# A change to a kernel

A Trainium2 kernel in Tile for eight cores. Each change is traced through the code before it is run; then its result is given, and at the end why.

## The inputs

From the reference program:

~~~python
kernel_name = 'mk_perceiver_d1_seqx_r4_394631'
~~~

The reference program's inputs, by name, type and shape, before any split over the cores:

~~~text
x: bfloat16 [128, 32, 256]
ctx_768: bfloat16 [128, 257, 192]
L0_xattn_Wq: bfloat16 [256, 512]
L0_xattn_Wk: bfloat16 [192, 512]
L0_xattn_Wv: bfloat16 [192, 512]
L0_xattn_Wo: bfloat16 [512, 256]
L0_xattn_bo: bfloat16 [256]
L0_attn_ln_g: bfloat16 [256]
L0_attn_ln_b: bfloat16 [256]
L0_attn_Wx: bfloat16 [256, 256]
L0_attn_Ww: bfloat16 [256, 256]
L0_attn_bw: bfloat16 [256]
L0_attn_Wk: bfloat16 [256, 256]
L0_attn_Wv: bfloat16 [256, 256]
L0_attn_Wr: bfloat16 [256, 256]
L0_attn_Wo: bfloat16 [256, 256]
L0_ffn_U1: bfloat16 [256, 64]
L0_ffn_V1: bfloat16 [64, 1024]
L0_ffn_b1: bfloat16 [1024]
L0_ffn_U2: bfloat16 [1024, 64]
L0_ffn_V2: bfloat16 [64, 256]
L0_ffn_b2: bfloat16 [256]
~~~

## The kernel

This version passes the check below.

~~~python
import numpy as np
import ml_dtypes
import concourse.bass as bass
from concourse import mybir
from concourse.libnrt import PhysicalAddress, get_dma_mask_from_physical, logical_to_physical_core_id
BF = mybir.dt.bfloat16
F32 = mybir.dt.float32
U32 = mybir.dt.uint32
AF = mybir.ActivationFunctionType
OP = mybir.AluOpType
EPS = 1e-5
LIM = 40.0
def input_shard_spec():
    s = ("core_a", "core_b", "hbm")
    return {"x": (s, None, None), "ctx_768": (s, None, None)}
def _consts():
    ident = np.eye(128)
    mr = np.zeros((128, 256))
    mk = np.zeros((128, 256))
    sel = np.zeros((128, 256))
    for b in range(4):
        o = 32 * b
        for i in range(16):
            t = 16 + i
            c = b * 16 + i
            mr[o + 16:o + t + 1, c] = -1
            sel[o + t, c] = -1
            mk[o + i + 1:o + 16, c] = -1
        for k in range(2):
            m = 8 + 16 * k
            for i in range(8):
                c = 64 + b * 16 + k * 8 + i
                mr[o + m:o + m + i + 1, c] = -1
                sel[o + m + i, c] = -1
                s = m - 8 + i
                mk[o + s + 1:o + m, c] = -1
        for t in range(32):
            m = (t // 8) * 8 + 4
            c = 128 + b * 32 + t
            sel[o + t, c] = -1
            if t >= m:
                mr[o + m:o + t + 1, c] = -1
                mk[o + m:o + t + 1, c] = 1
            else:
                mr[o + t + 1:o + m, c] = 1
                mk[o + t + 1:o + m, c] = -1
    big = np.concatenate([mr, mk, sel], axis=1)
    selz = np.zeros((128, 8, 64))
    maskl = np.zeros((128, 4, 32))
    maskv = np.zeros((128, 8))
    for h in range(8):
        selz[64, h] = 1
        for b in range(4):
            selz[96 + h * 4 + b, h] = 1
            maskl[96 + h * 4 + b, b] = 1
            for g in range(4):
                maskv[g * 32 + h * 4 + b, h] = 1
    maskk = np.zeros((128, 4, 8, 4))
    for t in range(4):
        for half in range(2):
            maskk[64 * half:64 * half + 64, t, 2 * t + half, :] = 1
    e0 = np.zeros((128, 128))
    e0[0] = 1
    allc = np.concatenate([ident, big, selz.reshape(128, 512), maskl.reshape(128, 128), maskv,
                           maskk.reshape(128, 128), e0], axis=1).astype(ml_dtypes.bfloat16)
    dm = np.zeros((128, 2, 32), np.float32)
    for b in range(4):
        for s in range(32):
            for t in range(s, (s // 8) * 8 + 8):
                dm[32 * b + s, :, t] = 1
    ind = np.zeros((128, 4, 2, 128))
    es = np.zeros((128, 4, 32))
    for p in range(128):
        h4, si = p // 32, p % 32
        es[p, :, si] = 1
        for b in range(4):
            for hh in range(2):
                ind[p, b, hh, 96 + (4 * hh + h4) * 4 + b] = 1
    safe = np.concatenate([ind.reshape(128, 1024), es.reshape(128, 128)], axis=1).astype(ml_dtypes.bfloat16)
    return allc, dm.reshape(128, 64), safe
def kernel(tc, ins, outs):
    nc = tc.nc
    out = outs[0]
    allc_np, dm_np, safe_np = _consts()
    allc_d = nc.inline_tensor(allc_np, name="allc_tbl")
    dm_d = nc.inline_tensor(dm_np, name="dm_tbl")
    safe_d = nc.inline_tensor(safe_np, name="safe_tbl")
    NCC = allc_np.shape[1]
    with tc.sbuf_pool(name="w", bufs=1) as wp, tc.sbuf_pool(name="a", bufs=2) as ap, \
            tc.psum_pool(name="ps", bufs=1) as pp:
        V, S, G, T = nc.vector, nc.scalar, nc.gpsimd, nc.tensor
        def W(shape, dt, name):
            return wp.tile(shape, dt, name=name)
        def MM(shape, dt, name, tag="ma"):
            return pp.tile(shape, dt, name=name, tag=tag, bufs=2)
        S.preload_act_table_set("natural_log_exp_and_others")
        x_sb = W([128, 4, 256], BF, "x_sb")
        xd = ins["x"][:, :, :].flatten_outer_dims().rearrange("(g p) d -> p g d", p=128)
        ident = W([128, 128], BF, "ident")
        wk = W([128, 2, 512], BF, "wk")
        wq = W([128, 2, 512], BF, "wq")
        nc.sync.dma_start(out=x_sb[:, 0], in_=xd[:, 0])
        nc.scalar.dma_start(out=ident[:], in_=allc_d[:, 0:128])
        nc.sync.dma_start(out=wq[:], in_=ins["L0_xattn_Wq"][:, :].rearrange("(k p) c -> p k c", p=128))
        nc.scalar.dma_start(out=wk[:, 0, :], in_=ins["L0_xattn_Wk"][0:128, :])
        nc.scalar.dma_start(out=wk[0:64, 1, :], in_=ins["L0_xattn_Wk"][128:192, :])
        ctx = W([128, 16, 2, 256], BF, "ctx")
        cd = ins["ctx_768"]
        q2 = W([128, 16, 8, 32], BF, "q2")
        cl = W([16, 256], BF, "cl")
        V.memset(cl[:, 192:256], 0.0)
        V.memset(wk[64:128, 1, :], 0.0)
        V.memset(ctx[:, 0:4, :, 192:256], 1.0)
        V.memset(q2[64:128, 0:4], 0.0)
        for b0 in range(4, 16, 4):
            G.memset(ctx[:, b0:b0 + 4, :, 192:256], 1.0)
        def load_ctx(g):
            n = 2 if g == 0 else 4
            for b in range(4 * g, 4 * g + 4, n):
                for j in range(2):
                    nc.sync.dma_start(out=ctx[:, b:b + n, j, 0:192],
                                      in_=cd[b:b + n, j:256:2, :].rearrange("b p d -> p b d"))
        load_ctx(0)
        nc.sync.dma_start(out=x_sb[:, 1:4], in_=xd[:, 1:4])
        nc.scalar.dma_start(out=cl[:, 0:192], in_=cd[:, 256, :])
        tb = W([128, 904], BF, "tb")
        nc.sync.dma_start(out=tb[:], in_=allc_d[:, 896:1800])
        klbd = W([128, 4, 4, 128], BF, "klbd")
        G.memset(klbd[:, :, :, 0:96], 0.0)
        wv1 = W([128, 512], BF, "wv1")
        nc.sync.dma_start(out=wv1[:], in_=ins["L0_xattn_Wv"][0:128, :])
        wv2 = W([128, 512], BF, "wv2")
        w2x = W([128, 4, 512], BF, "w2x")
        G.memset(wv2[64:128], 0.0)
        G.memset(w2x[64:96], 0.0)
        nc.sync.dma_start(out=wv2[0:64, :], in_=ins["L0_xattn_Wv"][128:192, :])
        nc.sync.dma_start(out=w2x[0:64], in_=ins["L0_xattn_Wv"][128:192, :].unsqueeze(1).to_broadcast([64, 4, 512]))
        wo = W([128, 4, 256], BF, "wo")
        nc.sync.dma_start(out=wo[:], in_=ins["L0_xattn_Wo"][:, :].rearrange("(t p) d -> p t d", p=128))
        bo = W([128, 256], BF, "bo")
        nc.sync.dma_start(out=bo[:], in_=ins["L0_xattn_bo"][:].partition_broadcast(128))
        load_ctx(1)
        ws = {}
        def load_ws(n):
            ws[n] = W([128, 2, 256], BF, "a" + n)
            nc.sync.dma_start(out=ws[n][:], in_=ins["L0_attn_" + n][:, :].rearrange("(k p) c -> p k c", p=128))
        for n in ("Wx", "Ww", "Wr"):
            load_ws(n)
        lng = W([128, 2], BF, "lng")
        lnb = W([128, 2], BF, "lnb")
        nc.sync.dma_start(out=lng[:], in_=ins["L0_attn_ln_g"][:].rearrange("(k p) -> p k", p=128))
        nc.sync.dma_start(out=lnb[:], in_=ins["L0_attn_ln_b"][:].rearrange("(k p) -> p k", p=128))
        bw = W([128, 256], BF, "bw")
        G.memset(bw[:], 0.0)
        nc.sync.dma_start(out=bw[0:1, :], in_=ins["L0_attn_bw"][:].unsqueeze(0))
        mm_ = W([128, 768], BF, "mm_")
        load_ws("Wk")
        load_ws("Wv")
        nc.sync.dma_start(out=mm_[:], in_=allc_d[:, 128:896])
        G.memset(q2[64:128, 4:16], 0.0)
        dm = W([128, 64], F32, "dm")
        nc.sync.dma_start(out=dm[:], in_=dm_d[:, :])
        load_ws("Wo")
        load_ctx(2)
        load_ctx(3)
        u1 = W([128, 2, 128], BF, "u1")
        v1 = W([65, 1024], BF, "v1")
        u2 = W([128, 8, 128], BF, "u2")
        v2 = W([65, 256], BF, "v2")
        PT = W([65, 4, 128], BF, "PT")
        QT = W([65, 4, 128], BF, "QT")
        def load_ffn():
            G.memset(u1[:], 0.0)
            G.memset(u2[:], 0.0)
            G.memset(PT[64:65], 1.0)
            G.memset(QT[64:65], 1.0)
            nc.gpsimd.dma_start(out=u1[:, :, 0:64], in_=ins["L0_ffn_U1"][:, :].rearrange("(k p) c -> p k c", p=128))
            nc.gpsimd.dma_start(out=v1[0:64, :], in_=ins["L0_ffn_V1"][:, :])
            nc.gpsimd.dma_start(out=v1[64:65, :], in_=ins["L0_ffn_b1"][:].unsqueeze(0))
            nc.gpsimd.dma_start(out=u2[:, :, 0:64], in_=ins["L0_ffn_U2"][:, :].rearrange("(k p) c -> p k c", p=128))
            nc.gpsimd.dma_start(out=v2[0:64, :], in_=ins["L0_ffn_V2"][:, :])
            nc.gpsimd.dma_start(out=v2[64:65, :], in_=ins["L0_ffn_b2"][:].unsqueeze(0))
        mrk = mm_[:, 0:512]
        msel = mm_[:, 512:768]
        selz = tb[:, 0:512].rearrange("p (h c) -> p h c", h=8)
        maskl = tb[:, 512:640]
        maskv = tb[:, 640:648]
        maskk = tb[:, 648:776].rearrange("p (t h b) -> p t h b", t=4, h=8)
        e0 = tb[:, 776:904]
        NB = 2
        K16 = [W([128, 2, 4, 32], BF, "K16_%d" % i) for i in range(NB)]
        K80 = [W([128, 2, 4, 32], BF, "K80_%d" % i) for i in range(NB)]
        K81 = [W([128, 2, 4, 32], BF, "K81_%d" % i) for i in range(NB)]
        Ac = [W([128, 2, 2, 32], BF, "Ac_%d" % i) for i in range(NB)]
        Abd = [W([128, 2, 2, 4, 32], BF, "Abd_%d" % i) for i in range(NB)]
        def rec_zero():
          for i in range(NB):
            for z in (K16[i], K80[i], K81[i], Ac[i], Abd[i]):
                G.memset(z[:], 0.0)
        mhalf = W([128, 1], F32, "mhalf")
        G.memset(mhalf[:], -0.5)
        def layernorm(src, dst, pre, fold2=False, pool=False):
            st = ap.tile([128, 6], F32, name=pre + "st")
            V.bn_stats(out=st[:], in_=src)
            mv = ap.tile([128, 2], F32, name=pre + "mv")
            V.bn_aggr(out=mv[:], in_=st[:])
            rs = ap.tile([128, 1], F32, name=pre + "rs")
            if pool:
                ve = ap.tile([128, 1], F32, name=pre + "ve")
                V.tensor_scalar(ve[:], mv[:, 1:2], EPS, None, OP.add)
                G.tensor_tensor(rs[:], ve[:], mhalf[:], OP.pow)
            else:
                lv = ap.tile([128, 1], F32, name=pre + "lv")
                vv = ap.tile([128, 1], F32, name=pre + "vv")
                if fold2:
                    V.tensor_scalar(vv[:], mv[:, 1:2], 1.0 + EPS, EPS * EPS, OP.mult, OP.add)
                else:
                    V.tensor_scalar(vv[:], mv[:, 1:2], EPS, None, OP.add)
                S.activation(lv[:], vv[:], AF.Ln)
                S.activation(rs[:], lv[:], AF.Exp, scale=-0.5)
            V.tensor_scalar(dst, src, mv[:, 0:1], rs[:], OP.subtract, OP.mult)
        qT = W([128, 4, 512], BF, "qT")
        q1 = W([128, 16, 8, 32], BF, "q1")
        wkT = W([128, 4, 256], BF, "wkT")
        def queries(g):
            xn = ap.tile([128, 256], BF, name="xn")
            layernorm(x_sb[:, g, :], xn[:], "l1")
            xnT_ps = MM([128, 2, 128], BF, "xnT_ps")
            for k in range(2):
                T.transpose(xnT_ps[:, k, :], xn[:, k * 128:(k + 1) * 128], ident[:])
            xnT = ap.tile([128, 2, 128], BF, name="xnT")
            V.tensor_copy(xnT[:], xnT_ps[:])
            if g == 0:
                wkT_ps = MM([128, 4, 2, 128], BF, "wkT_ps", tag="st")
                for t in range(4):
                    for k in range(2):
                        T.transpose(wkT_ps[:, t, k, :], wk[:, k, t * 128:(t + 1) * 128], ident[:])
                S.copy(wkT[:], wkT_ps[:].rearrange("p t k c -> p t (k c)"))
            q_ps = MM([128, 4, 128], F32, "q_ps")
            for t in range(4):
                for k in range(2):
                    T.matmul(q_ps[:, t, :], wq[:, k, t * 128:(t + 1) * 128], xnT[:, k, :], start=(k == 0), stop=(k == 1))
            qs = qT[:, :, g * 128:(g + 1) * 128]
            S.copy(qs, q_ps[:])
            if g == 0:
                pre["ct"] = ct_pair(0)
            for k in range(2):
                p1 = [MM([128, 4, 128], F32, "qp%d" % half) for half in range(2)]
                for t in range(4):
                    for half in range(2):
                        r = slice(64 * half, 64 * half + 64)
                        T.matmul(p1[half][:, t, :], wkT[r, t, k * 128:(k + 1) * 128], qs[r, t, :], start=True, stop=True)
                for half in range(2):
                    n = 128 if k == 0 else 64
                    o = (q1 if k == 0 else q2)[0:n, 4 * g:4 * g + 4, half:8:2, :].rearrange("p b t s -> p t b s")
                    i_ = p1[half][0:n].rearrange("p t (b s) -> p t b s", b=4)
                    e_ = (V.tensor_copy if half == 0 else S.copy)(o, i_)
                    if half == 0:
                        anchors["dve"] = e_
            if g == 0:
                pre["p"] = scores(0, pre["ct"][:, 0])
        clT = W([128, 2, 16], BF, "clT")
        def leftover():
            clT_ps = MM([128, 2, 16], BF, "clT_ps", tag="mr")
            for k in range(2):
                T.transpose(clT_ps[:, k, :], cl[:, k * 128:(k + 1) * 128], ident[0:16, 0:16])
            V.tensor_copy(clT[:], clT_ps[:])
            clTx = W([128, 2, 4, 8, 4], BF, "clTx")
            for k in range(2):
                V.tensor_copy(clTx[:, k], clT[:, k].rearrange("p (g b) -> p g b", g=4).unsqueeze(2).to_broadcast([128, 4, 8, 4]))
            kl_ps = MM([128, 4, 16], F32, "kl_ps", tag="mr")
            for t in range(4):
                for k in range(2):
                    T.matmul(kl_ps[:, t, :], wk[:, k, t * 128:(t + 1) * 128], clT[:, k, :], start=(k == 0), stop=(k == 1))
            kl = W([128, 4, 16], BF, "kl")
            V.tensor_copy(kl[:], kl_ps[:])
            for g in range(4):
                V.tensor_tensor(klbd[:, g, :, 96:128].rearrange("p t (h b) -> p t h b", h=8),
                                kl[:, :, 4 * g:4 * g + 4].unsqueeze(2).to_broadcast([128, 4, 8, 4]),
                                maskk, OP.mult)
            vl_ps = MM([128, 512], F32, "vl_ps", tag="mr")
            T.matmul(vl_ps[:], clTx[:, 0].rearrange("p g h b -> p (g h b)"), wv1[:], start=True, stop=False)
            T.matmul(vl_ps[:], clTx[:, 1].rearrange("p g h b -> p (g h b)"), wv2[:], start=False, stop=True)
            vl = W([128, 512], BF, "vl")
            V.tensor_tensor(vl[:].rearrange("p (h c) -> p h c", h=8), vl_ps[:].rearrange("p (h c) -> p h c", h=8),
                            maskv.unsqueeze(2).to_broadcast([128, 8, 64]), OP.mult)
            for g in range(4):
                nc.sync.dma_start(out=w2x[96:128, g, :], in_=vl[32 * g:32 * g + 32, :])
        lngf = W([128, 2], F32, "lngf")
        lnbf = W([128, 2], F32, "lnbf")
        wzr = W([128, 2, 512], BF, "wzr")
        xb = W([128, 4, 256], F32, "xb")
        def weights():
            G.tensor_copy(lngf[:], lng[:])
            G.tensor_copy(lnbf[:], lnb[:])
            wxT_ps = MM([128, 2, 2, 128], BF, "wxT_ps", tag="mr")
            for k in range(2):
                for m in range(2):
                    T.transpose(wxT_ps[:, m, k, :], ws["Wx"][:, k, m * 128:(m + 1) * 128], ident[:])
            wxT = W([128, 2, 256], BF, "wxT")
            V.tensor_copy(wxT[:], wxT_ps[:].rearrange("p m k c -> p m (k c)"))
            wxw_ps = MM([128, 2, 256], F32, "wxw_ps", tag="mr")
            for k in range(2):
                for m in range(2):
                    T.matmul(wxw_ps[:, k, :], wxT[:, m, k * 128:(k + 1) * 128], ws["Ww"][:, m, :], start=(m == 0), stop=(m == 1))
            V.tensor_copy(wzr[:, :, 0:256], wxw_ps[:])
            G.tensor_scalar(wzr[:, :, 256:512], ws["Wr"][:], -1.0, None, OP.mult)
        osb = W([128, 4, 256], BF, "osb")
        def left_scores(g, U2, safe=None):
            sl = MM([128, 128], F32, "sl")
            for t in range(4):
                T.matmul(sl[:], klbd[:, g, t, :], qT[:, t, g * 128:(g + 1) * 128], start=(t == 0),
                         stop=(t == 3 and safe is None))
            pl = ap.tile([128, 128], BF, name="pl")
            if safe is None:
                S.activation(pl[96:128], sl[96:128], AF.Exp, scale=0.125)
            else:
                for b in range(4):
                    for hh in range(2):
                        for i in range(2):
                            nmE = ap.tile([128, 128], BF, name="nmE")
                            V.tensor_scalar(nmE[:], safe[:, 1024:1152], nmx[:, b, hh, i:i + 1], None, OP.mult)
                            T.matmul(sl[:], safe[:, (b * 2 + hh) * 128:(b * 2 + hh + 1) * 128], nmE[:], start=False,
                                     stop=(b == 3 and hh == 1 and i == 1))
                slm = ap.tile([128, 128], F32, name="slm")
                V.tensor_tensor(slm[96:128], sl[96:128], maskl[96:128], OP.mult)
                S.activation(pl[96:128], slm[96:128], AF.Exp, scale=0.125)
            plm = ap.tile([128, 128], BF, name="plm")
            G.tensor_tensor(plm[96:128], pl[96:128], maskl[96:128], OP.mult)
            G.tensor_copy(U2[96:128], plm[96:128].unsqueeze(1).to_broadcast([32, 8, 128]))
        nmx = W([128, 4, 2, 2], F32, "nmx")
        acc = W([128, 512], F32, "acc")
        G.memset(acc[:], 0.0)
        ones = W([128, 128], BF, "ones")
        G.memset(ones[:], 1.0)
        def row_max(bb, ctT):
            dg = ap.tile([128, 2, 2, 256], BF, name="dg")
            V.memset(dg[:], 0.0)
            for hh in range(2):
                rm = MM([128, 264], F32, "rm", tag="mr")
                for k in range(2):
                    T.matmul(rm[:, 0:256], (q1 if k == 0 else q2)[:, bb, 4 * hh:4 * hh + 4].rearrange("p h s -> p (h s)"),
                             ctT[:, k, :], start=(k == 0), stop=(k == 1))
                for k in range(2):
                    T.matmul(rm[:, 256:257], (q1 if k == 0 else q2)[:, bb, 4 * hh:4 * hh + 4].rearrange("p h s -> p (h s)"),
                             clT[:, k, bb:bb + 1], start=(k == 0), stop=(k == 1))
                m = ap.tile([128, 1], F32, name="m")
                V.reduce_max(out=m[:], in_=rm[:, 0:257], axis=mybir.AxisListType.X)
                nm = nmx[:, bb % 4, hh]
                hi = ap.tile([128, 1], BF, name="hi")
                V.tensor_scalar(hi[:], m[:], -1.0, None, OP.mult)
                V.tensor_copy(nm[:, 0:1], hi[:])
                V.tensor_tensor(nm[:, 1:2], m[:], nm[:, 0:1], OP.add)
                V.tensor_scalar(nm[:, 1:2], nm[:, 1:2], -1.0, None, OP.mult)
                for i in range(2):
                    V.tensor_scalar(dg[:, hh, i, hh * 128:hh * 128 + 128], ident[:], nm[:, i:i + 1], None, OP.mult)
            return dg
        def ct_pair(bb):
            ct_ps = pp.tile([128, 2, 2, 256], BF, name="ct_ps", tag="ct", bufs=1)
            ctT2 = ap.tile([128, 2, 2, 256], BF, name="ctT2", bufs=3)
            for b2 in range(2):
                for j in range(2):
                    for k in range(2):
                        T.transpose(ct_ps[:, b2, k, j * 128:(j + 1) * 128],
                                    ctx[:, bb + b2, j, k * 128:(k + 1) * 128], ident[:])
            anchors["dve"] = V.tensor_copy(ctT2[:], ct_ps[:])
            return ctT2
        def scores(bb, ctT, safe=None):
            dg = None if safe is None else row_max(bb, ctT)
            st = pp.tile([128, 2, 256], F32, name="st", tag="st", bufs=2)
            for j in range(2):
                for k in range(2):
                    anchors["pe"] = T.matmul(st[:, j, :], ctT[:, k, j * 128:(j + 1) * 128],
                                             (q1 if k == 0 else q2)[:, bb].rearrange("p h s -> p (h s)"),
                                             start=(k == 0), stop=(k == 1 and safe is None))
                if safe is not None:
                    for i in range(4):
                        T.matmul(st[:, j, :], ones[:], dg[:, i // 2, i % 2, :], start=False, stop=(i == 3))
            pT = ap.tile([128, 2, 256], BF, name="pT", bufs=3)
            anchors["act"] = S.activation(pT[:], st[:], AF.Exp, scale=0.125)
            return pT
        anchors, pre = {}, {}
        def attention(g, hook=None, safe=None):
            if safe is None:
                G.tensor_tensor(xb[:, g, :], x_sb[:, g, :], bo[:], OP.add)
            U1 = ap.tile([128, 8, 128], BF, name="U1")
            U2 = ap.tile([128, 8, 128], BF, name="U2")
            for b in range(4):
                bb = 4 * g + b
                if b % 2 == 0:
                    ctT2 = pre.pop("ct", None) or ct_pair(bb)
                pT = pre.pop("p", None) or scores(bb, ctT2[:, b % 2], safe)
                u = pp.tile([128, 2, 256], F32, name="u", tag="u", bufs=1)
                for j in range(2):
                    T.matmul(u[:, 0, :], ctx[:, bb, j, 0:128], pT[:, j, :], start=(j == 0), stop=(j == 1))
                for j in range(2):
                    T.matmul(u[0:96, 1, :], ctx[:, bb, j, 128:224], pT[:, j, :], start=(j == 0), stop=(j == 1))
                V.tensor_copy(U1[:, :, b * 32:(b + 1) * 32], u[:, 0, :].rearrange("p (h s) -> p h s", h=8))
                S.copy(U2[0:96, :, b * 32:(b + 1) * 32], u[0:96, 1, :].rearrange("p (h s) -> p h s", h=8))
                if hook is not None:
                    hook(b)
                if b == (3 if g == 0 else 2) and safe is None:
                    left_scores(g, U2)
            if safe is not None:
                left_scores(g, U2, safe)
            o_ps = MM([128, 4, 128], F32, "o_ps")
            z_ps = MM([128, 4, 128], F32, "z_ps")
            for t in range(4):
                for half in range(2):
                    h = 2 * t + half
                    T.matmul(z_ps[64 * half:64 * half + 64, t, :], selz[:, h, :], U2[:, h, :], start=True, stop=True)
            for t in range(4):
                for half in range(2):
                    h = 2 * t + half
                    o = o_ps[64 * half:64 * half + 64, t, :]
                    T.matmul(o, wv1[:, h * 64:(h + 1) * 64], U1[:, h, :], start=True, stop=False)
                    T.matmul(o, w2x[:, g, h * 64:(h + 1) * 64], U2[:, h, :], start=False, stop=True)
            rz = ap.tile([128, 4, 128], F32, name="rz")
            lz = ap.tile([128, 4, 128], F32, name="lz")
            S.activation(lz[:], z_ps[:], AF.Ln)
            S.activation(rz[:], lz[:], AF.Exp, scale=-1.0)
            if safe is None:
                lc = ap.tile([128, 512], F32, name="lc")
                lzf = lz[:].rearrange("p t c -> p (t c)")
                G.tensor_scalar(lc[:], lzf, LIM, -LIM, OP.min, OP.max)
                G.tensor_tensor(lc[:], lc[:], lzf, OP.subtract)
                G.tensor_tensor(lc[:], lc[:], lc[:], OP.mult)
                G.tensor_tensor(acc[:], acc[:], lc[:], OP.add)
            oT = ap.tile([128, 4, 128], BF, name="oT")
            V.tensor_tensor(oT[:], o_ps[:], rz[:], OP.mult)
            y_ps = MM([128, 256], F32, "y_ps")
            for t in range(4):
                T.matmul(y_ps[:], oT[:, t, :], wo[:, t, :], start=(t == 0), stop=(t == 3))
            x1 = ap.tile([128, 256], F32, name="x1", bufs=4)
            V.tensor_tensor(x1[:], y_ps[:], xb[:, g, :], OP.add)
            return x1
        def recurrence(g, x1, hook=None):
            i = g % NB
            tag = "mr" if g < 3 else "ma"
            xn2 = ap.tile([128, 256], BF, name="xn2")
            layernorm(x1[:], xn2[:], "l2", fold2=True)
            t_ps = MM([128, 2, 128], BF, "t_ps", tag=tag)
            for k in range(2):
                T.transpose(t_ps[:, k, :], xn2[:, k * 128:(k + 1) * 128], ident[:])
            xT = ap.tile([128, 2, 128], BF, name="xT")
            for k in range(2):
                V.tensor_scalar(xT[:, k, :], t_ps[:, k, :], lngf[:, k:k + 1], lnbf[:, k:k + 1], OP.mult, OP.add)
            zr_ps = MM([128, 512], F32, "zr_ps", tag=tag)
            for k in range(2):
                T.matmul(zr_ps[:], xT[:, k, :], wzr[:, k, :], start=(k == 0), stop=False)
            T.matmul(zr_ps[:, 0:256], e0, bw[:], start=False, stop=True)
            ee = ap.tile([128, 512], F32, name="ee")
            S.activation(ee[:], zr_ps[:], AF.Exp)
            lw = ap.tile([128, 512], BF, name="lw")
            S.activation(lw[:], ee[:], AF.Ln, bias=1.0)
            ll = ap.tile([128, 512], BF, name="ll")
            V.tensor_scalar(ll[:], lw[:], 20.0, None, OP.min)
            kv_ps = MM([128, 512], F32, "kv_ps", tag=tag)
            for c in range(2):
                for k in range(2):
                    T.matmul(kv_ps[:, c * 128:(c + 1) * 128], ws["Wk"][:, k, c * 128:(c + 1) * 128], xT[:, k, :],
                             start=(k == 0), stop=(k == 1))
            for k in range(2):
                T.matmul(kv_ps[:, 256:512], xT[:, k, :], ws["Wv"][:, k, :], start=(k == 0), stop=(k == 1))
            kv = ap.tile([128, 512], BF, name="kv")
            S.copy(kv[:], kv_ps[:])
            v = kv[:, 256:512]
            RE = ap.tile([128, 2, 512], BF, name="RE")
            for c in range(2):
                ex = MM([128, 512], F32, "ex", tag=tag)
                T.matmul(ex[:], ll[:, c * 128:(c + 1) * 128], mrk, start=True, stop=False)
                T.matmul(ex[:, 0:256], ll[:, 256 + c * 128:256 + (c + 1) * 128], msel, start=False, stop=True)
                last = S.activation(RE[:, c, :], ex[:], AF.Exp)
            if hook is not None:
                hook(last)
            R = RE[:, :, 0:256]
            kk = kv[:, 0:256].rearrange("p (c b s) -> p c b s", c=2, b=4)
            Kd = ap.tile([128, 2, 4, 32], BF, name="Kd")
            e8 = RE[:, :, 320:384].rearrange("p c (b k s) -> p c b k s", b=4, k=2)
            V.tensor_tensor(K16[i][:, :, :, 0:16], kk[:, :, :, 0:16],
                            RE[:, :, 256:320].rearrange("p c (b s) -> p c b s", b=4), OP.mult)
            V.tensor_tensor(K80[i][:, :, :, 0:8], kk[:, :, :, 0:8], e8[:, :, :, 0, :], OP.mult)
            V.tensor_tensor(K81[i][:, :, :, 16:24], kk[:, :, :, 16:24], e8[:, :, :, 1, :], OP.mult)
            V.tensor_tensor(Kd[:], kk, RE[:, :, 384:512].rearrange("p c (b s) -> p c b s", b=4), OP.mult)
            At = [MM([128, 2, 2, 32], F32, "At%d" % half, tag=tag) for half in range(2)]
            for b in range(4):
                for c in range(2):
                    for half in range(2):
                        r = slice(64 * half, 64 * half + 64)
                        od = At[half][32 * b:32 * b + 32, 0, c, :]
                        dd = At[half][32 * b:32 * b + 32, 1, c, :]
                        T.matmul(od[:, 16:32], K16[i][r, c, b, :], R[r, c, b * 16:b * 16 + 16], start=True, stop=False,
                                 tile_position=(64 * half, 32 * b), skip_group_check=True)
                        T.matmul(od[:, 24:32], K81[i][r, c, b, :], R[r, c, 64 + b * 16 + 8:64 + b * 16 + 16], start=False,
                                 stop=True, tile_position=(64 * half, 32 * b), skip_group_check=True)
                        T.matmul(od[:, 8:16], K80[i][r, c, b, :], R[r, c, 64 + b * 16:64 + b * 16 + 8], start=True, stop=True,
                                 tile_position=(64 * half, 32 * b), skip_group_check=True)
                        T.matmul(dd, Kd[r, c, b, :], R[r, c, 128 + b * 32:128 + b * 32 + 32], start=True, stop=True,
                                 tile_position=(64 * half, 32 * b), skip_group_check=True)
            for half in range(2):
                V.tensor_copy(Ac[i][:, half, :, 8:32], At[half][:, 0, :, 8:32])
                V.copy_predicated(Ac[i][:, half], dm[:].bitcast(U32).rearrange("p (c t) -> p c t", c=2), At[half][:, 1])
            for b in range(4):
                q = slice(32 * b, 32 * b + 32)
                V.tensor_copy(Abd[i][q, :, :, b, :], Ac[i][q])
            g_ps = MM([128, 2, 128], F32, "g_ps", tag=tag)
            for c in range(2):
                for half in range(2):
                    h = 2 * c + half
                    T.matmul(g_ps[64 * half:64 * half + 64, c, :], v[:, h * 64:(h + 1) * 64],
                             Abd[i][:, half, c].rearrange("p b t -> p (b t)"), start=True, stop=True)
            gT = ap.tile([128, 2, 128], BF, name="gT")
            (V.tensor_copy if g == 3 else S.copy)(gT[:], g_ps[:])
            y_ps = MM([128, 256], F32, "y2_ps", tag=tag)
            for c in range(2):
                T.matmul(y_ps[:], gT[:, c, :], ws["Wo"][:, c, :], start=(c == 0), stop=(c == 1))
            x2 = ap.tile([128, 256], F32, name="x2", bufs=4)
            V.tensor_tensor(x2[:], y_ps[:], x1[:], OP.add)
            return x2
        def norm3(g, x2):
            xn3 = ap.tile([128, 256], BF, name="xn3", bufs=4)
            layernorm(x2[:], xn3[:], "l3", pool=(g == 3))
            return xn3
        def rmsT(g, xn3, x3T):
            t_ps = MM([128, 2, 128], BF, "t3_ps", tag="st" if g == 2 else "mr" if g < 2 else "ma")
            for k in range(2):
                T.transpose(t_ps[:, k, :], xn3[:, k * 128:(k + 1) * 128], ident[:])
            V.tensor_copy(x3T[:, :, g * 128:(g + 1) * 128], t_ps[:])
        def ffn(g0, n, mid, x3T, tags=("u", "ct", "st", "st")):
            bufs = {"u": 1, "ct": 1}
            N = 128 * n
            F = 4 // n if n < 4 else 1
            p_ps = pp.tile([128, 512], F32, name="p_ps", tag=tags[0], bufs=bufs.get(tags[0], 2))
            for k in range(2):
                T.matmul(p_ps[:, 0:N], u1[:, k, :], x3T[:, k, g0 * 128:g0 * 128 + N], start=(k == 0), stop=(k == 1))
            PTf = PT[:, g0:g0 + n].rearrange("p g t -> p (g t)")
            V.tensor_copy(PTf[0:64, :], p_ps[0:64, 0:N])
            q_ps = pp.tile([128, 512], F32, name="fq_ps", tag=tags[1], bufs=bufs.get(tags[1], 2))
            for f0 in range(0, 8, F):
                h_ps = MM([128, F, N], F32, "h_ps", tag=tags[2])
                H = ap.tile([128, F, N], BF, name="H%d" % n, bufs=3)
                for f in range(F):
                    T.matmul(h_ps[:, f, :], v1[:, (f0 + f) * 128:(f0 + f + 1) * 128], PTf, start=True, stop=True)
                S.activation(H[:], h_ps[:], AF.Gelu_apprx_tanh)
                for f in range(F):
                    T.matmul(q_ps[:, 0:N], u2[:, f0 + f, :], H[:, f, :], start=(f0 + f == 0), stop=(f0 + f == 7))
            V.tensor_copy(QT[0:64, g0:g0 + n].rearrange("p g t -> p (g t)"), q_ps[0:64, 0:N])
            for g in range(g0, g0 + n):
                y_ps = MM([128, 256], F32, "y3_ps", tag=tags[3])
                T.matmul(y_ps[:], QT[:, g, :], v2[:], start=True, stop=True)
                V.tensor_tensor(osb[:, g, :], y_ps[:], mid[g][:], OP.add)
        x3T = W([128, 2, 512], BF, "x3T")
        od = out[:, :, :].flatten_outer_dims().rearrange("(r g p) f -> p g r f", r=8, g=4)
        with tc.block(schedule_with_timeline_sim=True):
            with tc.manual_schedule(engines={mybir.EngineType.PE, mybir.EngineType.Activation, mybir.EngineType.DVE}):
                queries(0)
            with tc.issue_after(anchors["pe"].ins), tc.issue_after(anchors["act"].ins), tc.issue_after(anchors["dve"].ins):
                mid, nrm, mark, x1s = [], {}, [], {}
                for g in range(4):
                    def hook(b, g=g):
                        if b == (3 if g == 0 else 1):
                            if g < 3:
                                queries(g + 1)
                            if g == 0:
                                leftover()
                            if g == 1:
                                load_ffn()
                        if (g, b) == (1, 0):
                            rec_zero()
                            weights()
                    order = ((), (0,), (1,), (2, 3))
                    x1s[g] = attention(g, hook)
                    for r in order[g]:
                        mid.append(recurrence(r, x1s[r], mark.append))
                        if r < 3:
                            nrm[r] = norm3(r, mid[r])
                            rmsT(r, nrm[r], x3T)
                nrm[3] = norm3(3, mid[3])
                rmsT(3, nrm[3], x3T)
                ffn(3, 1, mid, x3T, ("ma", "mr", "ma", "mr"))
                with tc.issue_after(mark[-1].ins):
                    ffn(0, 3, mid, x3T)
                okp = W([128, 1], F32, "okp")
                V.tensor_reduce(out=okp[:], in_=acc[:], op=OP.add, axis=mybir.AxisListType.X)
        every = W([128, 7, 1024], BF, "every")
        oks = W([128, 8], F32, "oks")
        okb = W([128, 8], BF, "okb")
        with tc.collective(replica_groups=[list(range(8))], shared_outs=[every[:], oks[:]], sems=5) as cc:
            cc.remote_dma_broadcast_einops(oks[:].unsqueeze(2), okp[:], remote_sem=cc.sems[4], repeat="R p f -> S p R f")
            cc.wait_inc(cc.sems[4], 16, acquire=[oks[:]])
            V.tensor_copy(okb[:], oks[:])
            for arm in tc.SwitchCoreId([mybir.EngineType.Pool, mybir.EngineType.SP], n=128):
                rank = arm.logical % 8
                base = arm.logical - rank
                phys = logical_to_physical_core_id(base)
                if rank:
                    pa = PhysicalAddress.from_phys(phys)
                    for g in range(4):
                        cc.remote_dma(every[:, rank - 1, g * 256:(g + 1) * 256], osb[:, g, :], remote_sem=cc.sems[g],
                                      pid=pa.pnc, routing_id=pa.rid,
                                      dma_engine_mask=get_dma_mask_from_physical(arm.pa.phys, phys))
                else:
                    cc.wait_entry_barrier(synchronizes=[every[:]])
                    for g in range(4):
                        inc = sum(bin(get_dma_mask_from_physical(logical_to_physical_core_id(base + r), phys)).count("1")
                                  for r in range(1, 8))
                        cc.wait_inc(cc.sems[g], inc, acquire=[every[:, :, g * 256:(g + 1) * 256]])
                        nc.sync.dma_start(out=od[:, g, 0], in_=osb[:, g, :])
                        nc.sync.dma_start(out=od[:, g, 1:8], in_=every[:, :, g * 256:(g + 1) * 256])
        ok_ps = MM([128, 8], F32, "ok_ps", tag="mr")
        T.matmul(ok_ps[:], ones[:], okb[:], start=True, stop=True)
        okm = W([128, 1], F32, "okm")
        V.tensor_reduce(out=okm[:], in_=ok_ps[:], op=OP.add, axis=mybir.AxisListType.X)
        bad = W([128, 1], mybir.dt.int32, "bad")
        V.tensor_scalar(bad[:], okm[:], 0.0, 0.5, OP.is_le, OP.is_lt)
        flag = nc.values_load(bad[0:1, 0:1], min_val=0, max_val=1)
        with tc.If(flag != 0, preferred_fallthrough_block=False):
            safe = W([128, 1152], BF, "safe")
            nc.sync.dma_start(out=safe[:], in_=safe_d[:, :])
            mid2 = []
            for g in range(4):
                x1 = attention(g, None, safe)
                mid2.append(recurrence(g, x1))
                rmsT(g, norm3(g, mid2[g]), x3T)
            ffn(0, 3, mid2, x3T)
            ffn(3, 1, mid2, x3T)
            all8 = W([128, 8, 1024], BF, "all8")
            with tc.collective(replica_groups=[list(range(8))], shared_outs=[all8[:]], sems=6) as cc:
                cc.remote_dma_broadcast_einops(all8[:], osb[:].rearrange("p g f -> p (g f)"), remote_sem=cc.sems[5],
                                               repeat="R p f -> S p R f")
                cc.wait_inc(cc.sems[5], 16, acquire=[all8[:]])
            for g in range(4):
                nc.sync.dma_start(out=od[:, g], in_=all8[:, :, g * 256:(g + 1) * 256])
~~~

## The check

Each version is built for the chip and then run in the instruction-level simulator with its race detector on. The run must end, and the outputs must be finite and agree with the reference within bounds. A version can fail by a data race, a semaphore race, a deadlock, NaN or inf, wrong values, a read of memory that it has not written, or a refusal by the build. The simulator fills memory that was never written with NaN and refuses most reads of bytes that still belong to an earlier tile. Tile gives a tile its slot at its first write; tiles of one tag take their slots in the order in which the code first writes them, while other ready work may be reordered; a deadlock over slots is found when the kernel is built.

## Change 1, to the kernel above

~~~diff
--- before.py
+++ after.py
@@ -568,7 +568,7 @@
                         if (g, b) == (1, 0):
                             rec_zero()
                             weights()
-                    order = ((), (0,), (1,), (2, 3))
+                    order = ((0,), (1,), (2,), (3,))
                     x1s[g] = attention(g, hook)
                     for r in order[g]:
                         mid.append(recurrence(r, x1s[r], mark.append))
~~~

### Trace

1. The single hunk replaces `order = ((), (0,), (1,), (2, 3))` with `((0,), (1,), (2,), (3,))`. No shape, tag, semaphore or index expression is edited. What moves is the trace position of `recurrence(r, ...)`, `norm3` and `rmsT`. `recurrence(0)` comes after `attention(0)`, `recurrence(1)` after `attention(1)`, and `recurrence(2)` after `attention(2)`. `recurrence(3)` still follows `attention(3)`. Buffers touched include `x1`, `K16/K80/K81/Ac/Abd`, `lngf`, `lnbf`, `wzr`, `bw`, `x3T`, and PSUM tags `mr`, `st` and `ma`.

2. Is `x1s[r]` defined at each call? `x1s[g] = attention(g, hook)` runs just before `for r in order[g]`, and now r = g each trip: x1s[0] at g=0, x1s[2] at g=2, x1s[3] at g=3. The `x1` tile has `bufs=4` and four are made. Closed by the assignment line.

3. Does `mid` keep its order? The appends run r = 0, 1, 2, 3, so `mid[r]` is the right index in `norm3(r, mid[r])`. `mark` gets two entries per recurrence, and `mark[-1]` still comes from `recurrence(3)`. Closed.

4. PSUM tags: `tag = "mr" if g < 3 else "ma"` depends on the row group, not on the trip. In trip 0 the `mr` users are `clT_ps`, `kl_ps`, `vl_ps` from `leftover()`, then `t_ps`, `zr_ps`, `kv_ps`, two `ex`, two `At`, `g_ps`, `y2_ps`, `t3_ps`. At most two are live together (`At0`, `At1`), with 2 slots. `rmsT(2)` takes `st` between `attention(2)` and `attention(3)`; its copy to `x3T` frees it. No slot cycle is visible.

5. Who prepares the operands of `recurrence(0)`? Its first uses are `layernorm(x1[:], xn2[:], "l2", fold2=True)` and two transposes, whose inputs are `x1` and `ident`, both written. Then comes `V.tensor_scalar(xT[:, k, :], t_ps[:, k, :], lngf[:, k:k + 1], lnbf[:, k:k + 1], OP.mult, OP.add)`. It reads `lngf` and `lnbf`, which are separate F32 tiles from the loaded `lng` and `lnb`.

6. Where are `lngf` and `lnbf` written? Only in `weights()`: `G.tensor_copy(lngf[:], lng[:])` and `G.tensor_copy(lnbf[:], lnb[:])`. Where does `weights()` run? The only call is in the hook, under `if (g, b) == (1, 0)`. Trip g=0 calls the hook with b = 0, 1, 2, 3: at b=3 it does `queries(1)` and `leftover()`, and the pair (0, 0..3) never equals (1, 0). So at the end of trip 0, `weights()` has not been traced.

7. Could dependency tracking move the copy ahead of the read? The tracker takes RAW from earlier accesses in code order. The read at trip 0 has no earlier writer, and the copy at trip 1 is a later write, which must follow the read as WAR. Reordering of ready work cannot invert that. In the old order `recurrence(0)` came after `attention(1)`, whose b=0 hook had traced `weights()`; that is the supply that has been lost. The read therefore meets two tiles that have no data, and not even a slot from a first write.

8. Other operands in the same call. `wzr` is read by `T.matmul(zr_ps[:], xT[:, k, :], wzr[:, k, :], ...)`; its writers, `V.tensor_copy(wzr[:, :, 0:256], wxw_ps[:])` and `G.tensor_scalar(wzr[:, :, 256:512], ...)`, are also inside `weights()`. It is unwritten as well.

9. `rec_zero()` is under the same condition. `K16[0]` gets columns 0:16 in `recurrence(0)`, but the matmul reads `K16[i][r, c, b, :]`, all 32, so columns 16:32 are unwritten. `Abd[0]` has only its diagonal blocks copied, while the `g_ps` matmul reads all `b`. `Ac[0]` columns 0:8 are only partly predicated in. For trips 1 to 3 the memsets have been traced, so `recurrence(1..3)` has its zeros and weights.

10. `load_ffn()` at (1, 1) still precedes `ffn`. The guarded `tc.If` branch is traced after everything, so its operands exist. Neither adds a fault.

11. Forecast: the earliest fault is the read of `lngf`/`lnbf` in `recurrence(0)`, certain on every schedule because their only writer comes later in the trace; `wzr` and the zeroed tiles follow. Were the bytes read anyway, NaN would come next, but the unwritten read comes first. The printed lines do not show whether the builder or the simulator reports it; either way, it is a read of memory never written.

Verdict before the run: it reads memory that it has not written, or goes out of bounds (chance of passing: 2 in 100).

### Result

The version read memory that it had not written, or went out of bounds.

~~~text
concourse.bass_interp.WorkerFailure: Worker process crashed during simulation: 1 (exit code 1), 2 (exit code 1), 3 (exit code 1), 4 (exit code 1), 5 (exit code 1), 6 (exit code 1), 7 (exit code 1), 8 (exit code 1)
Worker 1 raised RuntimeError: Attempt to read data for sbuf tensor lngf_197 (id: 52) accessed memory that's uninitialized
(The other workers' errors are in this exception's `raised`, and on stderr.)
~~~

## Trying a fix

Step 6 found this fault: worker 1's uninitialized tensor lngf_197 (id: 52) is its lngf. Both weights() and rec_zero() must precede recurrence(0). Testing (0, 3) keeps them after leftover() and supplies steps 8 and 9's tiles too, without restoring the old order.

~~~diff
--- before.py
+++ after.py
@@ -566,5 +566,5 @@
                             if g == 1:
                                 load_ffn()
-                        if (g, b) == (1, 0):
+                        if (g, b) == (0, 3):
                             rec_zero()
                             weights()
~~~

The hook at (0, 3) now traces both calls once, before recurrence(0), so lngf, lnbf, wzr and both sets of zeroed tiles have writers; every source load is traced earlier. The tile count and space are unchanged. The new risk is slot order: wxT_ps and wxw_ps follow vl_ps on mr, and t3_ps for group 2 precedes attention(3) on st. Each is released by its own copy, so no cycle appears. Chance of passing: 90 in 100.

The patched version passed the check.

The build found no slot deadlock in the patched version, and the run found no unwritten read or race on the paths that it executed; it was not run on a chip. The patch cures the fault and keeps the new `order` whole. It gives up the old place of both calls: their work is now traced before `left_scores(0)` instead of in `attention(1)`. `weights()` has no other call, so no second place needs mending.

## Why change 1 failed

A read needs a write traced before it: a later write to the same tile can only wait for the read. The code's order and the message agree with this rule. The old `order` protected these lines, because it ran `recurrence(0)` at the end of trip 1, after the (1, 0) hook.

On a chip (not run) the scale, the shift and `wzr` would be whatever SBUF held, so group 0's result would be wrong.

The trace in hindsight. The forecast was right, by the right cause. Steps 6 and 7 decided it.

Step 3 has a false count: `mark` gets one entry per recurrence, not two, because `hook(last)` stands after the `for c in range(2)` loop. Its conclusion, that `mark[-1]` comes from `recurrence(3)`, still holds.

The further faults in steps 8 and 9 were not reported by the failing run, which stopped at its first unwritten read. They go beyond the tiles that step 9 names: `K80[0]` and `K81[0]` would also lack their zeros. The patched version has none of them, since both calls moved.

Step 4's slot claim was judged by eye. The failing run reached simulation and the patched version passed, so neither build found a deadlock over slots, which agrees with it. In the patched version `wxT_ps` and `wxw_ps` join that step's list of trip-0 `mr` users.

To carry over. When a call is moved earlier in a Tile trace, list every tile it reads and find the writes, with their hooks or conditions, that supply all the bytes it reads; each must be traced before the read in the call's new place. A write to part of the tile, as in step 9, does not supply the rest.
